# A change to a kernel

A Trainium2 kernel in Tile for eight cores. Each change is traced through the code before it is run; then its result is given, and at the end why.

## The inputs

From the reference program:

~~~python
kernel_name = 'mk_adaln_ffn_d1_seqx_r8_b13512'
~~~

The reference program's inputs, by name, type and shape, before any split over the cores:

~~~text
x: bfloat16 [32, 32, 256]
cond_2048: bfloat16 [32, 256]
L0_cond_coupling: bfloat16 [256, 256]
L0_cond_bias: bfloat16 [256]
L0_ffn_router_w: bfloat16 [256, 32]
L0_ffn_w_gate: bfloat16 [32, 256, 96]
L0_ffn_w_up: bfloat16 [32, 256, 96]
L0_ffn_w_down: bfloat16 [32, 96, 256]
L0_ffn_ws_gate: bfloat16 [256, 512]
L0_ffn_ws_up: bfloat16 [256, 512]
L0_ffn_ws_down: bfloat16 [512, 256]
~~~

## The kernel

This version passes the check below.

~~~python
import concourse.bass as bass
import concourse.tile as tile
from concourse import mybir
from concourse.dve_ops import TENSOR_ADD_SAT, TENSOR_SCALAR_MUL_SAT
F32 = mybir.dt.float32
BF16 = mybir.dt.bfloat16
ALU = mybir.AluOpType
ACT = mybir.ActivationFunctionType
T, NB, H, NJ = 32, 4, 256, 2
DT, EPS, ALPHA, BETA, CLAMP = 0.01, 0.08, 0.7, 0.8, 20.0
SHARD = ("core_a", "core_b", "hbm")
NE, NI, NS = 32, 96, 512
NK = NE * NI // 128
BOUNDS = (0, 8, 16, 24, 32)
def input_shard_spec():
    return {"x": (SHARD, None, None), "cond_2048": (SHARD, None)}
def linear_coefs():
    c = DT * EPS / 2.0
    b = BETA
    keys = ("pi", "Q", "R2", "R3", "R4")
    def comb(*terms):
        return {k: sum(f * v.get(k, 0.0) for f, v in terms) for k in keys}
    pi, Q, R2, R3, R4 = ({k: 1.0} for k in keys)
    p2 = comb((1 - c * b, pi), (c / 200, Q))
    p3 = comb((1, pi), (c / 200, R2), (-c * b, p2))
    p4 = comb((1, pi), (2 * c / 200, R3), (-2 * c * b, p3))
    w = comb((1 / 3, p2), (2 / 3, p3), ((1 - c * b) / 3, p4), (-1 / 3, pi), (c / 200, R4))
    sd2 = comb((-1, pi))
    sd3 = comb((1, Q), (-1, p2))
    sd4 = comb((1 / 3, Q), (-2 / 3, p3))
    sda = comb((1 / 3, R2), (2 / 3, R3), (-2 / 3, p3), (-1 / 3, p4))
    ps = w["R4"]
    w = {k: (v if k == "pi" else v / ps) for k, v in w.items()}
    for r in (sd2, sd3, sd4, sda):
        r["pi"] *= ps
    return dict(sd2=sd2, sd3=sd3, sd4=sd4, sda=sda, w=w), ps
class Feeder:
    def __init__(self):
        self.q = {"pe": [], "act": [], "dve": [], "pool": [], "sp": []}
        self.now = 0
    def add(self, eng, cost, fn, deps=(), front=False):
        item = dict(eng=eng, cost=cost, fn=fn, deps=list(deps), at=None)
        self.q[eng].insert(0 if front else len(self.q[eng]), item)
        return item
    LAG = {"pe": dict(act=8, dve=7, pe=0, pool=8), "act": dict(act=1, dve=4, pe=4, pool=4), "dve": dict(act=2, dve=1, pe=4, pool=2),
           "pool": dict(act=4, dve=4, pe=5, pool=1)}
    def ready(self, item, strict):
        for d in item["deps"]:
            if d["at"] is None or (strict and self.now - d["at"] < self.LAG[d["eng"]][item["eng"]]):
                return False
        return True
    def feed(self, eng, budget, tick=1):
        q = self.q[eng]
        i = 0
        while i < len(q):
            if q[i]["cost"] <= budget and self.ready(q[i], True):
                item = q.pop(i)
                item["fn"]()
                item["at"] = self.now
                budget -= item["cost"]
            elif eng == "pe":
                break
            else:
                i += 1
        self.now += tick
    def drain_one(self, eng):
        q = self.q[eng]
        if q and self.ready(q[0], False):
            item = q.pop(0)
            item["fn"]()
            item["at"] = self.now
            return True
        return False
    def drain(self, engines=("pe", "act", "dve", "pool", "sp")):
        moved = True
        while moved:
            moved = False
            for eng in engines:
                moved = self.drain_one(eng) or moved
        assert len(engines) < 5 or not any(self.q.values()), {k: len(v) for k, v in self.q.items()}
def kernel(tc, ins, outs):
    nc = tc.nc
    out = outs[0]
    x, cond = ins["x"], ins["cond_2048"]
    coup, bias = ins["L0_cond_coupling"], ins["L0_cond_bias"]
    eng = mybir.EngineType
    LC, PS = linear_coefs()
    PLO, PHI = (-CLAMP - ALPHA / BETA) / PS, (CLAMP - ALPHA / BETA) / PS
    with (
        tc.sbuf_pool(name="const", bufs=1) as cp,
        tc.sbuf_pool(name="work", bufs=3) as wp,
        tc.sbuf_pool(name="ffn", bufs=2) as fp,
        tc.tile_pool(name="dram", bufs=2, space=bass.MemoryType.DRAM) as dp,
    ):
        xt = cp.tile([128, H], BF16, name="xt")
        cb = cp.tile([NB, H], BF16, name="cb")
        bb = cp.tile([1, H], BF16, name="bb")
        cr = cp.tile([128, NJ, H], BF16, name="cr")
        nc.sync.dma_start(out=cb[:], in_=cond[:, :])
        nc.scalar.dma_start(out=cr[:], in_=coup[:, :].rearrange("(j m) k -> m j k", m=128))
        nc.sync.dma_start(out=xt[:], in_=x[:, :, :].rearrange("b t h -> t b h"))
        nc.sync.dma_start(out=bb[:], in_=bias[None, :])
        xtl = cp.tile([32, H], BF16, name="xtl")
        xtr = cp.tile([96, H], BF16, name="xtr")
        rwb = cp.tile([128, NJ, NE], BF16, name="rwb")
        wg = cp.tile([128, NJ, NE * NI], BF16, name="wg")
        wu = cp.tile([128, NJ, NE * NI], BF16, name="wu")
        wd = cp.tile([128, NK, H], BF16, name="wd")
        sg_w = cp.tile([128, NJ, NS], BF16, name="sg_w")
        su_w = cp.tile([128, NJ, NS], BF16, name="su_w")
        sd_w = cp.tile([128, 4, H], BF16, name="sd_w")
        nc.sync.dma_start(out=rwb[:], in_=ins["L0_ffn_router_w"][:, :].rearrange("(j p) e -> p j e", p=128))
        nc.sync.dma_start(out=sg_w[:], in_=ins["L0_ffn_ws_gate"][:, :].rearrange("(j p) s -> p j s", p=128))
        nc.sync.dma_start(out=su_w[:], in_=ins["L0_ffn_ws_up"][:, :].rearrange("(j p) s -> p j s", p=128))
        for e0 in (0, 16):
            for w, src in ((wg, "L0_ffn_w_gate"), (wu, "L0_ffn_w_up")):
                for j in range(NJ):
                    nc.sync.dma_start(out=w[:, j, e0 * NI:(e0 + 16) * NI].rearrange("p (e i) -> p e i", i=NI),
                                      in_=ins[src][e0:e0 + 16, j * 128:(j + 1) * 128, :].rearrange("e p i -> p e i"))
        for k0 in (0, NK // 2):
            nc.sync.dma_start(out=wd[:, k0:k0 + NK // 2, :],
                              in_=ins["L0_ffn_w_down"][:, :, :].rearrange("e i h -> (e i) h").rearrange("(k p) h -> p k h", p=128)[:, k0:k0 + NK // 2, :])
        nc.sync.dma_start(out=sd_w[:], in_=ins["L0_ffn_ws_down"][:, :].rearrange("(k p) h -> p k h", p=128))
        for u in range(2):
            nc.sync.dma_start(out=xtl[u * 16:u * 16 + 16, :], in_=x[:, BOUNDS[-2] + u:BOUNDS[-1]:2, :])
        for u in range(6):
            nc.sync.dma_start(out=xtr[u * 16:u * 16 + 16, :], in_=x[:, u:BOUNDS[-2]:6, :])
        CT = cp.tile([128, NJ, H], BF16, name="CT")
        CT23 = cp.tile([128, NJ, H], BF16, name="CT23")
        CT13 = cp.tile([128, NJ, H], BF16, name="CT13")
        ehat = cp.tile([128, T, 3, NJ, NB], F32, name="ehat")
        qtr = cp.tile([128, NJ, BOUNDS[-2] + 1, NB], F32, name="qtr")
        qft = cp.tile([128, NJ, 32], F32, name="qft")
        yT = cp.tile([128, NJ, 96], BF16, name="yT")
        ones = cp.tile([1, 128], BF16, name="ones")
        pb = cp.tile([128, 8], F32, name="pb")
        pb3 = cp.tile([128, 8], F32, name="pb3")
        pi0 = cp.tile([128, 8], F32, name="pi0")
        q0 = cp.tile([128, 8], F32, name="q0")
        warm = cp.tile([128, 1], F32, name="warm")
        ident = cp.tile([128, 128], BF16, name="ident")
        sel = cp.tile([NE, NE * NI], BF16, name="sel")
        cws = [(cp.tile([32, NE], BF16, name=f"cwz{i}"), cp.tile([32, 32], BF16, name=f"cwt{i}")) for i in range(2)]
        q2s = [cp.tile([128, 2, NJ, 128], BF16, name=f"q2{i}") for i in range(3)]
        zer = cp.tile([128, 32], BF16, name="zer")
        Qxs = [cp.tile([128, 8, 4], F32, name=f"Qx{i}") for i in range(2)]
        KF = [cp.tile([128, 8, 4], F32, name=f"KF{i}") for i in range(5)]
        KT = {}
        with tc.psum_pool(name="scan", bufs=1) as sp, tc.manual_schedule(engines={eng.PE, eng.Activation, eng.DVE, eng.Pool}):
            nc.gpsimd.memset(ident[:], 0.0)
            nc.gpsimd.affine_select(out=ident[:], in_=ident[:], compare_op=ALU.not_equal, fill=1.0,
                                    base=0, pattern=[[-1, 128]], channel_multiplier=1)
            nc.vector.memset(warm[:], 0.0)
            nc.scalar.activation(warm[:], warm[:], ACT.Silu)
            nc.vector.memset(zer[:], 0.0)
            nc.vector.memset(ones[:], 1.0)
            for kf, (U, r) in zip(KF, ((200.0, 1.0), (200.0, 1.0), (200.0, 1.0), (200.0 / 3.0, 1.0 / 3.0), (200.0, 2.0 / 3.0))):
                nc.vector.memset(kf[:], 0.0)
                nc.vector.memset(kf[:, :, 0], -r / (3.0 * U ** 3))
                nc.vector.memset(kf[:, :, 2], r / U)
            for qx in Qxs:
                nc.vector.memset(qx[:], 0.0)
            for key, cols in (("pi", ("sd3", "sd4", "sda", "w")), ("Q", ("sd4", "sda", "w"))):
                kt = KT[key] = cp.tile([128, len(cols), 8], F32, name=f"K{key}")
                for i, col in enumerate(cols):
                    nc.vector.memset(kt[:, i, :], LC[col][key])
            for z, _ in cws:
                nc.vector.memset(z[:], 0.0)
            nc.vector.memset(qft[:], 0.0)
            for q2 in q2s:
                nc.vector.memset(q2[:], 0.0)
            R = [[sp.tile([128, 512], F32, name=f"R{i}{b}") for b in range(2)] for i in range(2)]
            for i in range(2):
                for b in range(2):
                    nc.tensor.matmul(R[i][b][:, 0:32], lhsT=ident[:], rhs=zer[:], start=True, stop=True)
            pc = sp.tile([128, 16], BF16, name="lgT")
            for j in range(NJ):
                nc.tensor.transpose(pc[:, j * 4:j * 4 + 4], cb[:, j * 128:(j + 1) * 128], ident[0:4, 0:4])
            nc.vector.tensor_scalar_mul(q0[:], pc[:, 0:8], 200.0)
            T0 = wp.tile([128, 8], BF16, name="Tt")
            nc.scalar.activation(T0[:], q0[:], ACT.Tanh, scale=1.0 / 200.0)
            nc.vector.tensor_scalar(pi0[:], pc[:, 0:8], 1.0 / PS, -ALPHA / BETA / PS, op0=ALU.mult, op1=ALU.add)
            for o in (Qxs[0][:, :, 1:4], R[1][0][:, 0:8], R[1][1][:, 0:32].rearrange("p (e c) -> p e c", c=4)[:, :, 1:4]):
                src = q0[:].unsqueeze(2).broadcast_to((128, 8, 3)) if len(o.shape) == 3 else q0[:]
                nc.vector.tensor_scalar(o, src, 200.0 * CLAMP, -200.0 * CLAMP, op0=ALU.min, op1=ALU.max)
            nc.vector.tensor_scalar(pb[:], pi0[:], LC["sd2"]["pi"], -ALPHA / BETA, op0=ALU.mult, op1=ALU.add)
            nc.vector.tensor_scalar(pb3[:], pi0[:], LC["sd3"]["pi"], -ALPHA / BETA, op0=ALU.mult, op1=ALU.add)
            for jk in range(NJ):
                pT = sp.tile([128, H], BF16, name=f"GU{jk}")
                for jm in range(NJ):
                    nc.tensor.transpose(pT[:, jm * 128:(jm + 1) * 128], cr[:, jm, jk * 128:(jk + 1) * 128], ident[:])
                if jk == 0:
                    nc.vector.tensor_copy(CT[:, jk, :], pT[:])
                else:
                    nc.scalar.copy(CT[:, jk, :], pT[:])
            px = sp.tile([128, NJ, 128], F32, name="O")
            for j in range(NJ):
                nc.tensor.matmul(px[:, j, :], lhsT=xt[:, j * 128:(j + 1) * 128], rhs=ident[:], start=(j == 0), stop=False, skip_group_check=True)
            def add_bias(ta, tb):
                for j in range(NJ):
                    nc.tensor.matmul(px[:, j, ta:tb], lhsT=bb[:, j * 128:(j + 1) * 128], rhs=ones[:, ta:tb], start=False, stop=True, skip_group_check=True)
            add_bias(0, 3 * NB)
            nc.vector.tensor_tensor(KF[0][:, :, 3].rearrange("p (j b) -> p j b", b=NB), px[:, :, 0:NB], pb[:].rearrange("p (j b) -> p j b", b=NB), op=ALU.add)
            def ehat_first(ta, tb, c):
                f = 2.0 / 3.0 if c == 1 else 1.0
                nc.vector.tensor_scalar(ehat[:, ta:tb, c].rearrange("p t j b -> p j t b"),
                                        px[:, :, ta * NB:tb * NB].rearrange("p j (t b) -> p j t b", b=NB), f, -f * ALPHA / BETA, op0=ALU.mult, op1=ALU.add)
            for jk in range(NJ):
                nc.scalar.mul(CT23[:, jk, :], CT[:, jk, :], 2.0 / 3.0)
            fd = Feeder()
            def ehat_item(ta, tb, j):
                def f():
                    nc.vector.tensor_scalar_add(ehat[:, ta:tb, 0, j, :], px[:, j, ta * NB:tb * NB].rearrange("p (t b) -> p t b", b=NB), -ALPHA / BETA)
                return f
            i_x = fd.add("pe", 8, lambda: add_bias(3 * NB, 128))
            i_e = [fd.add("dve", 130, ehat_item(ta, tb, j), [i_x]) for ta, tb in ((3, 10), (10, 18), (18, 25), (25, T)) for j in range(NJ)]
            def ehat_part(ta, tb, c):
                def f():
                    nc.scalar.activation(ehat[:, ta:tb, c], ehat[:, ta:tb, 0], ACT.Copy, scale=2.0 / 3.0 if c == 1 else 1.0)
                return f
            def sel_items(c0, c1):
                fd.add("pool", 1, lambda: nc.gpsimd.memset(sel[:, c0:c1], 1.0))
                for mul, b0 in ((1, 0), (-1, NI - 1)):
                    fd.add("pool", 1, lambda mul=mul, b0=b0: nc.gpsimd.affine_select(
                        out=sel[:, c0:c1], in_=sel[:, c0:c1], compare_op=ALU.is_ge, fill=0.0, base=mul * c0 + b0,
                        pattern=[[mul, c1 - c0]], channel_multiplier=-NI * mul))
            for c0 in range(0, NE * NI, 384):
                sel_items(c0, c0 + 384)
            fd.add("act", 120, lambda: nc.scalar.mul(rwb[:], rwb[:], 0.5))
            for ta, tb in ((3, 7), (7, 12), (12, 17), (17, 22), (22, 27), (27, T)):
                for c in (1, 2):
                    fd.add("act", 240, ehat_part(ta, tb, c), i_e if tb > 25 else i_e[0:2] if tb <= 10 else i_e[0:6])
            def route(NT, rows, lgp, cwz, cwt, tl, late=False):
                st = {}
                def mk(name, shape, dt=F32):
                    st[name] = tl(shape, dt, name)
                    return st[name]
                def r_max():
                    nc.vector.max(mk("m8", [32, 8])[rows, :], lgp()[rows, 0:NE])
                def r_mk():
                    nc.vector.tensor_scalar(mk("mk", [32, NE])[rows, :], lgp()[rows, 0:NE], st["m8"][rows, 3:4], None, op0=ALU.is_ge)
                def r_th():
                    nc.scalar.activation(mk("th", [32, NE])[rows, :], lgp()[rows, 0:NE], ACT.Tanh, bias=st["m8"][rows, 0:1], scale=-1.0)
                def r_dn():
                    nc.vector.tensor_scalar_add(mk("dn", [32, NE])[rows, :], st["th"][rows, :], 1.0)
                def r_dna():
                    nc.scalar.activation(mk("dn", [32, NE])[rows, :], st["th"][rows, :], ACT.Copy, bias=1.0)
                def r_e1():
                    nc.vector.scalar_tensor_tensor(mk("e1", [32, NE])[rows, :], in0=st["th"][rows, :], scalar=-1.0, op0=ALU.add, in1=st["mk"][rows, :], op1=ALU.mult)
                def r_rc(c0=0, c1=NE):
                    rc = mk("rc", [32, NE]) if c0 == 0 else st["rc"]
                    nc.vector.reciprocal(rc[rows, c0:c1], st["dn"][rows, c0:c1])
                def r_rcp(c0):
                    def r_rcq():
                        r_rc(c0, c0 + 8)
                    return r_rcq
                def r_ex():
                    nc.vector.scalar_tensor_tensor(mk("ex", [32, NE])[rows, :], in0=st["th"][rows, :], scalar=-1.0, op0=ALU.add, in1=st["rc"][rows, :], op1=ALU.mult)
                def r_ems():
                    nc.vector.scalar_tensor_tensor(mk("em", [32, NE])[rows, :], in0=lgp()[rows, 0:NE], scalar=st["m8"][rows, 3:4], op0=ALU.is_ge,
                                                   in1=st["ex"][rows, :], op1=ALU.mult, accum_out=mk("ss", [32, 1])[rows, :])
                def r_emu():
                    nc.vector.scalar_tensor_tensor(mk("em", [32, NE])[rows, :], in0=st["e1"][rows, :], scalar=1.0, op0=ALU.mult,
                                                   in1=st["rc"][rows, :], op1=ALU.mult, accum_out=mk("ss", [32, 1])[rows, :])
                def r_cwd():
                    nc.vector.tensor_scalar(cwz[rows, :], st["em"][rows, :], st["rs"][rows, :], None, op0=ALU.mult)
                def r_rs():
                    nc.vector.reciprocal(mk("rs", [32, 1])[rows, :], st["ss"][rows, :])
                def r_cw():
                    nc.scalar.activation(cwz[rows, :], st["em"][rows, :], ACT.Copy, scale=st["rs"][rows, :])
                def r_tr():
                    nc.vector.transpose(cwt[:], cwz[:])
                if late:
                    return [r_max, r_mk, r_th, r_dn, r_e1, r_rc, r_emu, r_rs, r_cwd, r_tr]
                return [("dve", r_max), ("act", r_th), ("act", r_dna), *[("dve", r_rcp(c0)) for c0 in range(0, NE, 8)],
                        ("dve", r_ex), ("dve", r_ems),
                        ("dve", r_rs), ("act", r_cw), ("dve", r_tr)]
            def mm_logits(dst, q2, part):
                for j in range(NJ):
                    nc.tensor.matmul(dst, lhsT=q2[:, part, j, :], rhs=rwb[:, j, :], start=(part == 0 and j == 0), stop=(part == 1 and j == NJ - 1))
            def mm_bcast(dst, cwt, i, NT):
                k = TILES[i][1]
                nc.tensor.matmul(dst, lhsT=sel[:, k * 128:(k + 1) * 128], rhs=cwt[:, 0:NT], start=True, stop=True)
            def mm_gu(G, U, kind, i, cols, qbc):
                for dst, we, ws in ((G, wg, sg_w), (U, wu, su_w)):
                    for j in range(NJ):
                        w = (we if kind == "e" else ws)[:, j, i * 128:(i + 1) * 128]
                        nc.tensor.matmul(dst[:, cols], lhsT=w, rhs=qbc[j], start=(j == 0), stop=(j == NJ - 1))
            TILES = [("s", k) for k in range(4)] + [("e", 3 * g + m) for m in range(3) for g in range(8)]
            def chunk(c):
                t0, t1 = BOUNDS[c], BOUNDS[c + 1]
                NT = (t1 - t0) * NB
                tok = slice(t0 * NB, t1 * NB)
                rows = slice(0, NT)
                q2 = q2s[c % 2]
                qbc = [q2[:, 0, j, 0:NT] for j in range(NJ)]
                qsrc = qtr[:, :, t0 + 1:t1 + 1, :].rearrange("p j t b -> p j (t b)")
                cwz, cwt = cws[c % 2]
                st = {}
                def conv_hi():
                    nc.scalar.activation(q2[:, 0, :, 0:NT], qsrc, ACT.Copy, scale=1.0 / 200.0)
                def conv_lo():
                    nc.vector.scalar_tensor_tensor(q2[:, 1, :, 0:NT], in0=qsrc, scalar=1.0 / 200.0, op0=ALU.mult, in1=q2[:, 0, :, 0:NT], op1=ALU.subtract)
                i_conv = [fd.add("act", 200, conv_hi)]
                i_lo = fd.add("dve", 130, conv_lo, i_conv)
                def logits():
                    st["lg"] = sp.tile([128, 512], F32, name="lgT")
                    for part in range(2):
                        mm_logits(st["lg"][:, 0:NE], q2, part)
                def bcast(m, h):
                    def f():
                        if m % 2 == 0 and h == 0:
                            cbp.append(sp.tile([128, 512], F32, name=("lgT", "GU0")[m // 2]))
                        c0 = m % 2 * 256
                        for k in range(h * 4, h * 4 + 4):
                            mm_bcast(cbp[m // 2][:, c0 + k * NT:c0 + (k + 1) * NT], cwt, 4 + 8 * m + k, NT)
                    return f
                def bevac(m):
                    def f():
                        nc.scalar.copy(cbc[:, m * 8 * NT:(m + 1) * 8 * NT], cbp[m // 2][:, m % 2 * 256:m % 2 * 256 + 8 * NT])
                    return f
                NG = 4
                n = len(TILES) // NG
                groups = [TILES[i * n:(i + 1) * n] for i in range(NG)]
                gs = [{} for _ in range(NG)]
                cbp = []
                cbc = fp.tile([128, NK * NT], BF16, name="cbc")
                hu, hw = (fp.tile([128, len(TILES) * NT], BF16, name=nm) for nm in ("huc", "hwc"))
                def gu(gi, slot):
                    def f():
                        if slot == 0:
                            gs[gi]["GU"] = sp.tile([128, 512], F32, name=f"GU{gi % 2}")
                        mm_gu(gs[gi]["GU"], gs[gi]["GU"][:, 256:512], *groups[gi][slot], slice(slot * NT, (slot + 1) * NT), qbc)
                    return f
                def silu(gi):
                    def f():
                        gs[gi]["sg"] = fp.tile([128, 256], BF16, name="sg", bufs=8)
                        nc.scalar.activation(gs[gi]["sg"][:, 0:n * NT], gs[gi]["GU"][:, 0:n * NT], ACT.Silu)
                    return f
                def cpu(gi):
                    def f():
                        gs[gi]["ub"] = fp.tile([128, 256], BF16, name="ub", bufs=8)
                        nc.scalar.copy(gs[gi]["ub"][:, 0:n * NT], gs[gi]["GU"][:, 256:256 + n * NT])
                    return f
                def mulh(gi):
                    def f():
                        nc.gpsimd.tensor_tensor(hu[:, gi * n * NT:(gi + 1) * n * NT], gs[gi]["sg"][:, 0:n * NT], gs[gi]["ub"][:, 0:n * NT], op=ALU.mult)
                    return f
                def mulc(i0, i1, e):
                    def f():
                        e.tensor_tensor(hw[:, i0 * NT:i1 * NT], hu[:, i0 * NT:i1 * NT], cbc[:, (i0 - 4) * NT:(i1 - 4) * NT], op=ALU.mult)
                    return f
                def down(i0, i1):
                    def f():
                        for i in range(i0, i1):
                            if i == 0:
                                st["O"] = sp.tile([128, NJ, NT], F32, name="O")
                            kind, k = TILES[i]
                            w, h = (wd, hw) if kind == "e" else (sd_w, hu)
                            for j in range(NJ):
                                nc.tensor.matmul(st["O"][:, j, :], lhsT=w[:, k, j * 128:(j + 1) * 128], rhs=h[:, i * NT:(i + 1) * NT],
                                                 start=(i == 0 and j == 0), stop=(i == len(TILES) - 1), skip_group_check=True)
                    return f
                ig0 = [fd.add("pe", 4, gu(0, s_), i_conv) for s_ in range(3)]
                p = fd.add("pe", 4, logits, [i_lo])
                ig0 += [fd.add("pe", 4, gu(0, s_), i_conv) for s_ in range(3, n)]
                for e_, r in route(NT, rows, lambda: st["lg"], cwz, cwt, lambda sh, dt, nm: fp.tile(sh, dt, name=nm)):
                    p = fd.add(e_, dict(dve=dict(r_rs=80, r_ems=165, r_max=105, r_tr=105, r_ex=105, r_rcq=120)[r.__name__] if e_ == "dve" else 0, act=150, pool=1)[e_], r, [p])
                i_cw = p
                su = []
                for gi in range(NG):
                    ig = ig0 if gi == 0 else [fd.add("pe", 4, gu(gi, s_), i_conv + (su[gi - 2] if gi >= 2 else [])) for s_ in range(n)]
                    su.append([fd.add("act", 50 + 27 * NT * n // 32, silu(gi), ig), fd.add("act", 50 + 27 * NT * n // 32, cpu(gi), ig)])
                i_h = [fd.add("pool", 2, mulh(gi), su[gi]) for gi in range(NG)]
                for i0 in (0, 2):
                    fd.add("pe", 4, down(i0, i0 + 2), i_h[0:1])
                i_b = [fd.add("act", 270, bevac(m), [fd.add("pe", 4, bcast(m, h), [i_cw] + su[2]) for h in range(2)]) for m in range(3)]
                for i0 in range(4, len(TILES), 4):
                    e_ = "dve" if i0 % 8 == 4 else "pool"
                    i_w = fd.add(e_, 140 if e_ == "dve" else 2, mulc(i0, i0 + 4, nc.vector if e_ == "dve" else nc.gpsimd),
                                 [i_b[(i0 - 4) // 8], i_h[i0 // n], i_h[(i0 + 3) // n]])
                    for i1 in (i0, i0 + 2):
                        p = fd.add("pe", 4, down(i1, i1 + 2), [i_w])
                def evac(ta, tb):
                    def f():
                        nc.scalar.copy(yT[:].rearrange("p j (u b v) -> p j u b v", b=NB, v=4)[:, :, ta % 6:ta % 6 + tb - ta, :, ta // 6],
                                       st["O"][:, :, (ta - t0) * NB:(tb - t0) * NB].rearrange("p j (u b) -> p j u b", b=NB))
                    return f
                cut = (t0 // 6 + 1) * 6
                for ta, tb in ((t0, cut), (cut, t1)):
                    fd.add("act", 150, evac(ta, tb), [p])
            def A(i):
                return R[i][0][:, 0:8]
            def Dx(i):
                return R[i][1][:, 0:32].rearrange("p (e c) -> p e c", c=4)
            def qslot(t):
                if t <= BOUNDS[-2]:
                    return qtr[:, :, t, :]
                u = t - 1 - BOUNDS[-2]
                c = u % 2 * 16 + u // 2
                return qft[:, :, c:c + 13:4]
            def v3(ap):
                return ap.rearrange("p (j b) -> p j b", b=NB)
            def x3(ap):
                return ap.unsqueeze(2).broadcast_to((128, ap.shape[1], 3))
            def mmT(i, b, Tt, W, lo=0, hi=4):
                for jm, jk in ((0, 0), (1, 0), (0, 1), (1, 1))[lo:hi]:
                    rhs = Tt[:, jk * 4:jk * 4 + 4]
                    o = A(i)[:, jm * 4:jm * 4 + 4] if b == 0 else Dx(i)[:, jm * 4:jm * 4 + 4, 1:4]
                    nc.tensor.matmul(o, lhsT=W[:, jk, jm * 128:(jm + 1) * 128], rhs=rhs if b == 0 else x3(rhs),
                                     start=False, stop=True, skip_group_check=True)
            def mmF(i, b, Fx):
                F = Fx[:, :, 3]
                nc.tensor.matmul(A(i) if b == 0 else Dx(i)[:, :, 1:4], lhsT=ident[:], rhs=F if b == 0 else x3(F),
                                 start=False, stop=True, skip_group_check=True)
            def passes(i, Tt, Fx, W, first, m):
                mmT(i, first, Tt, W)
                mmT(i, 1 - first, Tt, W, 0, m)
                mmF(i, first, Fx)
                mmT(i, 1 - first, Tt, W, m, 4)
                mmF(i, 1 - first, Fx)
            def stt(o, in0, sc, in1):
                nc.vector.scalar_tensor_tensor(o, in0=in0, scalar=sc, op0=ALU.mult, in1=in1, op1=ALU.add)
            def clip(o, src):
                nc.vector.tensor_scalar(o, src, 200.0 * CLAMP, -200.0 * CLAMP, op0=ALU.min, op1=ALU.max)
            def seeds(i, src, sc, add):
                for b in (0, 1):
                    if b == 0:
                        stt(A(i), src[:, :, 1], sc, add)
                    else:
                        stt(Dx(i)[:, :, 1:4], src[:, :, 1:4], sc, x3(add))
            def tanh(src, U):
                Tt = wp.tile([128, 8], BF16, name="Tt")
                nc.scalar.activation(Tt[:], src, ACT.Tanh, scale=1.0 / U)
                return Tt
            def cubic(src, kf):
                Fx = wp.tile([128, 8, 4], BF16, name="Fx")
                nc.vector.tensor_tensor_scan(Fx[:].rearrange("p e c -> p (e c)"), src.rearrange("p e c -> p (e c)"),
                                             kf[:].rearrange("p e c -> p (e c)"), 0.0, ALU.mult, ALU.add)
                return Fx
            def w8(name):
                return wp.tile([128, 8], F32, name=name)
            def l0(t, pi):
                m = wp.tile([128, 4, 8], F32, name="L0")
                nc.gpsimd.tensor_tensor(m[:], KT["pi"][:], pi.unsqueeze(1).broadcast_to((128, 4, 8)), op=ALU.mult)
                nc.gpsimd.tensor_tensor(m[:, 0:3, :], m[:, 0:3, :], ehat[:, t].rearrange("p c j b -> p c (j b)"), op=ALU.add)
                return m
            def e1(t):
                return ehat[:, t, 0].rearrange("p j b -> p (j b)")
            L0 = wp.tile([128, 3, 8], F32, name="L0")
            mQ = wp.tile([128, 3, 8], F32, name="mQ")
            L1 = wp.tile([128, 3, 8], F32, name="L1")
            S3 = wp.tile([128, 8], F32, name="S3")
            nc.gpsimd.tensor_tensor(L0[:], KT["pi"][:, 1:4, :], pi0[:].unsqueeze(1).broadcast_to((128, 3, 8)), op=ALU.mult)
            nc.gpsimd.tensor_tensor(mQ[:], KT["Q"][:], Qxs[0][:, :, 1].unsqueeze(1).broadcast_to((128, 3, 8)), op=ALU.mult)
            nc.gpsimd.tensor_tensor(L1[:], mQ[:], L0[:], op=ALU.add)
            nc.vector.tensor_tensor(v3(S3[:]), px[:, :, 0:NB], v3(pb3[:]), op=ALU.add)
            F1 = cubic(Qxs[0][:], KF[0])
            for c in range(1, 3):
                ehat_first(0, 1, c)
            for t in range(T):
                T1 = T0 if t == 0 else tanh(A(0), 200.0)
                Qx = Qxs[t % 2]
                Q = Qx[:, :, 1]
                if t > 0:
                    q = Dx(0)[:, :, 1:4]
                    clip(Qx[:, :, 1:4], q)
                    clip(A(1), q[:, :, 0])
                    clip(Dx(1)[:, :, 1:4], q)
                    F1 = cubic(Qx[:], KF[t % 2])
                if t > 0:
                    nc.scalar.copy(qslot(t), v3(Q))
                fd.feed("act", 400 if t else 0)
                if t == T - 1:
                    q2t = q2s[2]
                    i_hi = fd.add("act", 100, lambda: nc.scalar.activation(q2t[:, 0, :, 0:32], qft[:], ACT.Copy, scale=1.0 / 200.0), front=True)
                    fd.add("dve", 140, lambda: nc.vector.scalar_tensor_tensor(
                        q2t[:, 1, :, 0:32], in0=qft[:], scalar=1.0 / 200.0, op0=ALU.mult, in1=q2t[:, 0, :, 0:32], op1=ALU.subtract), [i_hi], front=True)
                if t in BOUNDS[1:-1]:
                    chunk(BOUNDS.index(t) - 1)
                if t > 0:
                    mQ = wp.tile([128, 3, 8], F32, name="mQ")
                    nc.vector.tensor_tensor(mQ[:], KT["Q"][:], Q.unsqueeze(1).broadcast_to((128, 3, 8)), op=ALU.mult)
                seeds(0, Qx, LC["sd3"]["Q"], S3[:] if t == 0 else L0[:, 0, :])
                if t > 0:
                    L1 = wp.tile([128, 3, 8], F32, name="L1")
                    nc.vector.tensor_tensor(L1[:], mQ[:], L0[:, 1:4, :], op=ALU.add)
                else:
                    nc.vector.tensor_tensor(L1[:, 0:2, :], L1[:, 0:2, :], ehat[:, 0, 1:3].rearrange("p c j b -> p c (j b)"), op=ALU.add)
                fd.feed("dve", 80 if t else 0)
                fd.feed("pool", 2)
                passes(1, T1, F1, CT, 0, 2)
                fd.feed("pe", 12 if t else 0)
                T2 = tanh(A(1), 200.0)
                if t == 0:
                    nc.scalar.mul(CT13[:, 0, :], CT[:, 0, :], 1.0 / 3.0)
                fd.feed("act", 500 if t else 0)
                F2 = cubic(Dx(1), KF[2])
                L2 = [w8(f"L2{i}") for i in range(2)]
                stt(L2[0][:], Dx(1)[:, :, 1], LC["sda"]["R2"], L1[:, 1, :])
                stt(L2[1][:], Dx(1)[:, :, 1], LC["w"]["R2"], L1[:, 2, :])
                stt(A(1), A(1), LC["sd4"]["R2"], L1[:, 0, :])
                stt(Dx(1)[:, :, 1:4], Dx(1)[:, :, 1:4], LC["sd4"]["R2"], x3(L1[:, 0, :]))
                fd.feed("dve", 120, 2)
                if t == 0:
                    for c in range(3):
                        ehat_first(1, 3, c)
                passes(0, T2, F2, CT, 0, 1)
                fd.feed("pe", 11 if t else 0)
                fd.feed("pool", 2, 0)
                T3 = tanh(A(0), 200.0)
                if t == 0:
                    nc.scalar.mul(CT13[:, 1, :], CT[:, 1, :], 1.0 / 3.0)
                fd.feed("act", 500 if t else 0)
                F3 = cubic(Dx(0), KF[4])
                R3 = Dx(0)
                w3 = w8("w3")
                stt(w3[:], Dx(0)[:, :, 1], LC["w"]["R3"], L2[1][:])
                stt(A(0), A(0), LC["sda"]["R3"], L2[0][:])
                stt(Dx(0)[:, :, 1:4], R3[:, :, 1:4], LC["sda"]["R3"], x3(L2[0][:]))
                fd.feed("dve", 165, 2)
                passes(1, T3, F3, CT23, 0, 1)
                fd.feed("pe", 4 if t % 8 >= 6 else 0)
                mmT(0, 0, T3, CT23)
                mmT(0, 1, T3, CT23)
                mmF(0, 1, F3)
                fd.feed("pool", 1, 0)
                T4 = tanh(A(1), 200.0 / 3.0)
                fd.feed("act", 500)
                F4 = cubic(Dx(1), KF[3])
                if t < T - 1:
                    pn = w8("pn")
                    nc.vector.custom_op(TENSOR_ADD_SAT, out=pn[:], in0=Dx(1)[:, :, 1], in1=w3[:], s0=PHI, s1=PLO)
                    fd.feed("dve", 165)
                    stt(KF[(t + 1) % 2][:, :, 3], pn[:], LC["sd2"]["pi"], e1(t + 1))
                    L0 = l0(t + 1, pn[:])
                mmT(0, 1, T4, CT13)
                mmF(0, 0, F3)
                mmF(0, 1, F4)
                mmT(0, 0, T4, CT13)
                mmF(0, 0, F4)
                fd.feed("pe", 13)
            t0 = BOUNDS[-2]
            NT = (T - t0) * NB
            rows = slice(0, NT)
            q2 = q2s[2]
            last = slice(NT - 13, NT, 4)
            D0 = v3(Dx(0)[:, :, 1])
            nc.vector.custom_op(TENSOR_SCALAR_MUL_SAT, out=q2[:, 0, :, last], in0=D0, s0=1.0 / 200.0, s1=1.0, imm2=CLAMP)
            nc.vector.custom_op(TENSOR_SCALAR_MUL_SAT, out=qft[:, :, last], in0=D0, s0=1.0 / 200.0, s1=1.0, imm2=CLAMP)
            nc.vector.tensor_tensor(q2[:, 1, :, last], qft[:, :, last], q2[:, 0, :, last], op=ALU.subtract)
            print("left", {k: len(v) for k, v in fd.q.items()})
            fd.drain(("act", "dve", "pool"))
            print("left", {k: len(v) for k, v in fd.q.items()})
            qbc = [q2[:, 0, j, 0:NT] for j in range(NJ)]
            GR = (0, 12, 22, 28)
            hu, hw = (cp.tile([128, len(TILES) * NT], BF16, name=nm) for nm in ("hu", "hw"))
            def bank(name):
                return sp.tile([128, 512], F32, name=name)
            def tail_gu(G, U, i0, i1):
                for i in range(i0, i1):
                    mm_gu(G, U, *TILES[i], slice((i - i0) * NT, (i - i0 + 1) * NT), qbc)
            def tail_sg(G, i0, i1):
                sg = fp.tile([128, 512], BF16, name="sgl")
                nc.scalar.activation(sg[:, 0:(i1 - i0) * NT], G[:, 0:(i1 - i0) * NT], ACT.Silu)
                return sg
            def tail_u(U, i0, i1):
                ub = fp.tile([128, 512], BF16, name="ubl")
                nc.scalar.copy(ub[:, 0:(i1 - i0) * NT], U[:, 0:(i1 - i0) * NT])
                return ub
            def tail_h(sg, U, i0, i1):
                nc.vector.tensor_tensor(hu[:, i0 * NT:i1 * NT], sg[:, 0:(i1 - i0) * NT], U[:, 0:(i1 - i0) * NT], op=ALU.mult)
            def tail_bc(B, i0, i1):
                for i in range(i0, i1):
                    mm_bcast(B[:, (i - i0) * NT:(i - i0 + 1) * NT], cwt, i, NT)
            def tail_w(B, i0, i1, b0):
                nc.vector.tensor_tensor(hw[:, i0 * NT:i1 * NT], hu[:, i0 * NT:i1 * NT], B[:, (i0 - b0) * NT:(i1 - b0) * NT], op=ALU.mult)
            def tail_down(dst, i0, i1):
                for i in range(i0, i1):
                    w, h = (wd, hw) if TILES[i][0] == "e" else (sd_w, hu)
                    for j in range(NJ):
                        nc.tensor.matmul(dst[:, j * NT:(j + 1) * NT], lhsT=w[:, TILES[i][1], j * 128:(j + 1) * 128], rhs=h[:, i * NT:(i + 1) * NT],
                                         start=(i == 0 and j == 0), stop=True, skip_group_check=True)
            lg = bank("lgT")
            for part in range(2):
                mm_logits(lg[:, 0:NE], q2, part)
            cwz, cwt = cws[1]
            for r in route(NT, rows, lambda: lg, cwz, cwt, lambda sh, dt, nm: fp.tile(sh, dt, name=nm), late=True):
                r()
            (G0, U0), (G1, U1) = R
            tail_gu(G0, U0, *GR[0:2])
            sg0 = tail_sg(G0, *GR[0:2])
            ub0 = tail_u(U0, *GR[0:2])
            tail_h(sg0, ub0, *GR[0:2])
            tail_gu(G1, U1, *GR[1:3])
            sg1 = tail_sg(G1, *GR[1:3])
            ub1 = tail_u(U1, *GR[1:3])
            G2, U2 = bank("GU0"), bank("GU1")
            tail_gu(G2, U2, *GR[2:4])
            sg2 = tail_sg(G2, *GR[2:4])
            B0, B1, B2 = bank("lgT"), G0, U0
            tail_bc(B0, 4, 12)
            tail_bc(B1, 12, 20)
            tail_bc(B2, 20, 28)
            fd.drain()
            tail_w(B0, 4, 12, 4)
            tail_h(sg1, ub1, *GR[1:3])
            tail_w(B1, 12, 20, 12)
            tail_h(sg2, U2, *GR[2:4])
            tail_w(B2, 20, 22, 20)
            tail_w(B2, 22, 28, 20)
            O, Z = G1, G2
            tail_down(O, 0, 4)
            NTE = BOUNDS[-2] * NB
            res1 = cp.tile([128, H], BF16, name="res1")
            po = U1[:].bitcast(BF16)
            for j in range(NJ):
                nc.tensor.transpose(po[0:NTE, j * 128:(j + 1) * 128], yT[:, j, :], ident[:])
            nc.vector.tensor_tensor(res1[0:NTE, :], po[0:NTE, 0:H], xtr[:], op=ALU.add)
            tail_down(O, 4, 22)
            yr = cp.tile([128, NJ * NT], BF16, name="yr")
            nc.scalar.copy(yr[:], O[:, 0:NJ * NT])
            nc.tensor.matmul(Z[0:NT, 0:H], lhsT=ident[0:NT, 0:NT], rhs=xtl[:], start=True, stop=False, skip_group_check=True)
            for i in range(22, 28):
                nc.tensor.matmul(Z[0:NT, 0:H], lhsT=hw[:, i * NT:(i + 1) * NT], rhs=wd[:, TILES[i][1], :], start=False, stop=True, skip_group_check=True)
            for j in range(NJ):
                nc.tensor.matmul(Z[0:NT, j * 128:(j + 1) * 128], lhsT=yr[:, j * NT:(j + 1) * NT], rhs=ident[:], start=False, stop=True, skip_group_check=True)
            res2 = cp.tile([32, H], BF16, name="res2")
            nc.vector.tensor_copy(res2[:, 0:128], Z[0:NT, 0:128])
            nc.scalar.copy(res2[:, 128:H], Z[0:NT, 128:H])
        every1 = cp.tile([128, 6 * H], BF16, name="every1")
        every2 = cp.tile([128, 2 * H], BF16, name="every2")
        for every, src, u, dst in ((every1, res1[0:NTE, :], 6, out[:, 0:t0, :]), (every2, res2[:], 2, out[:, t0:T, :])):
            with tc.collective(replica_groups=[list(range(8))], shared_outs=[every[:]], sems=1) as cc:
                (recv,) = cc.sems
                inc = cc.remote_dma_broadcast_einops(every[:], src, remote_sem=recv, repeat="R (u p) f -> S (R p) (u f)", sizes=dict(u=u))
                cc.wait_inc(recv, inc, acquire=[every[:]])
            nc.sync.dma_start(out=dst.rearrange("r (v u) h -> r v (u h)", u=u), in_=every[:])
~~~

## The check

Each version is built for the chip and then run in the instruction-level simulator with its race detector on. The run must end, and the outputs must be finite and agree with the reference within bounds. A version can fail by a data race, a semaphore race, a deadlock, NaN or inf, wrong values, a read of memory that it has not written, or a refusal by the build. The simulator fills memory that was never written with NaN and refuses most reads of bytes that still belong to an earlier tile. Tile gives a tile its slot at its first write; tiles of one tag take their slots in the order in which the code first writes them, while other ready work may be reordered; a deadlock over slots is found when the kernel is built.

## Change 1, to the kernel above

~~~diff
--- before.py
+++ after.py
@@ -139,8 +139,9 @@
         q0 = cp.tile([128, 8], F32, name="q0")
         warm = cp.tile([128, 1], F32, name="warm")
         ident = cp.tile([128, 128], BF16, name="ident")
-        sel = cp.tile([NE, NE * NI], BF16, name="sel")
-        cws = [(cp.tile([32, NE], BF16, name=f"cwz{i}"), cp.tile([32, 32], BF16, name=f"cwt{i}")) for i in range(2)]
+        sel = cp.tile([128, NE * NI], BF16, name="sel")
+        one = cp.tile([128, 192], BF16, name="one")
+        cws = [(cp.tile([32, NE], BF16, name=f"cwz{i}"), cp.tile([128, 32], BF16, name=f"cwt{i}")) for i in range(2)]
         q2s = [cp.tile([128, 2, NJ, 128], BF16, name=f"q2{i}") for i in range(3)]
         zer = cp.tile([128, 32], BF16, name="zer")
         Qxs = [cp.tile([128, 8, 4], F32, name=f"Qx{i}") for i in range(2)]
@@ -164,8 +165,9 @@
                 kt = KT[key] = cp.tile([128, len(cols), 8], F32, name=f"K{key}")
                 for i, col in enumerate(cols):
                     nc.vector.memset(kt[:, i, :], LC[col][key])
-            for z, _ in cws:
+            for z, zt in cws:
                 nc.vector.memset(z[:], 0.0)
+                nc.vector.memset(zt[:], 0.0)
             nc.vector.memset(qft[:], 0.0)
             for q2 in q2s:
                 nc.vector.memset(q2[:], 0.0)
@@ -218,14 +220,13 @@
                 def f():
                     nc.scalar.activation(ehat[:, ta:tb, c], ehat[:, ta:tb, 0], ACT.Copy, scale=2.0 / 3.0 if c == 1 else 1.0)
                 return f
-            def sel_items(c0, c1):
-                fd.add("pool", 1, lambda: nc.gpsimd.memset(sel[:, c0:c1], 1.0))
-                for mul, b0 in ((1, 0), (-1, NI - 1)):
-                    fd.add("pool", 1, lambda mul=mul, b0=b0: nc.gpsimd.affine_select(
-                        out=sel[:, c0:c1], in_=sel[:, c0:c1], compare_op=ALU.is_ge, fill=0.0, base=mul * c0 + b0,
-                        pattern=[[mul, c1 - c0]], channel_multiplier=-NI * mul))
-            for c0 in range(0, NE * NI, 384):
-                sel_items(c0, c0 + 384)
+            def sel_item(c0, c1, mul, b0, src):
+                fd.add("pool", 1, lambda: nc.gpsimd.affine_select(out=sel[:, c0:c1], in_=src, compare_op=ALU.is_ge, fill=0.0, base=mul * c0 + b0,
+                                                                  pattern=[[mul, c1 - c0]], channel_multiplier=-NI * mul))
+            fd.add("pool", 1, lambda: nc.gpsimd.memset(one[:], 1.0))
+            for c0 in range(0, NE * NI, 192):
+                sel_item(c0, c0 + 192, 1, 0, one[:])
+                sel_item(c0, c0 + 192, -1, NI - 1, sel[:, c0:c0 + 192])
             fd.add("act", 120, lambda: nc.scalar.mul(rwb[:], rwb[:], 0.5))
             for ta, tb in ((3, 7), (7, 12), (12, 17), (17, 22), (22, 27), (27, T)):
                 for c in (1, 2):
@@ -269,7 +270,7 @@
                 def r_cw():
                     nc.scalar.activation(cwz[rows, :], st["em"][rows, :], ACT.Copy, scale=st["rs"][rows, :])
                 def r_tr():
-                    nc.vector.transpose(cwt[:], cwz[:])
+                    nc.vector.transpose(cwt[0:32, :], cwz[:])
                 if late:
                     return [r_max, r_mk, r_th, r_dn, r_e1, r_rc, r_emu, r_rs, r_cwd, r_tr]
                 return [("dve", r_max), ("act", r_th), ("act", r_dna), *[("dve", r_rcp(c0)) for c0 in range(0, NE, 8)],
@@ -606,18 +607,18 @@
             tail_w(B0, 4, 12, 4)
             tail_h(sg1, ub1, *GR[1:3])
             tail_w(B1, 12, 20, 12)
-            tail_h(sg2, U2, *GR[2:4])
-            tail_w(B2, 20, 22, 20)
-            tail_w(B2, 22, 28, 20)
-            O, Z = G1, G2
-            tail_down(O, 0, 4)
             NTE = BOUNDS[-2] * NB
             res1 = cp.tile([128, H], BF16, name="res1")
             po = U1[:].bitcast(BF16)
+            O, Z = G1, G2
+            tail_down(O, 0, 12)
             for j in range(NJ):
                 nc.tensor.transpose(po[0:NTE, j * 128:(j + 1) * 128], yT[:, j, :], ident[:])
+            tail_h(sg2, U2, *GR[2:4])
             nc.vector.tensor_tensor(res1[0:NTE, :], po[0:NTE, 0:H], xtr[:], op=ALU.add)
-            tail_down(O, 4, 22)
+            tail_w(B2, 20, 22, 20)
+            tail_w(B2, 22, 28, 20)
+            tail_down(O, 12, 22)
             yr = cp.tile([128, NJ * NT], BF16, name="yr")
             nc.scalar.copy(yr[:], O[:, 0:NJ * NT])
             nc.tensor.matmul(Z[0:NT, 0:H], lhsT=ident[0:NT, 0:NT], rhs=xtl[:], start=True, stop=False, skip_group_check=True)
~~~

### Trace

1. The diff in order.
 - Hunk 1: `sel` grows from 32 to 128 partitions, a new `one` [128,192] BF16 appears, and `cwt0`/`cwt1` grow from 32 to 128 partitions.
 - Hunk 2: a DVE memset of each whole `cwt`.
 - Hunk 3: `sel` is now built by one Pool memset of `one` and 16 pairs of `affine_select` on 192 columns. It was 8 triples on 384.
 - Hunk 4: the transpose writes `cwt[0:32, :]`.
 - Hunk 5: the tail is reordered. `tail_down(O, 0, 12)` and the `yT` transposes move ahead of `tail_h(sg2, U2, ...)`, the `res1` add comes before both `tail_w(B2, ...)`, and `tail_down(O, 12, 22)` follows. Banks: G1 (O), U1 (`po`), U2 (tag GU1), U0 (B2), G2 (Z).

2. Space. Partitions do not change the bytes reserved per partition: `sel` stays at 6144 B and each `cwt` at 64 B. `one` adds 384 B. The large weights `wg`, `wu`, `wd` take 12288 B each, so the growth is negligible.

3. Values of `sel`. The first select keeps `in_=one` where `c0 + x - 96*p >= 0` and otherwise writes 0. The second keeps where `-c0 + 95 - x + 96*p >= 0`.
 - First trip, c0=0: columns 0..191. Partition 0 passes the first test everywhere and the second for x<=95. Partition 1 passes the first from x=96 and the second for x<=191. Partition 2 fails the first everywhere. Each one is right.
 - Middle trip, c0=1536: partition 16 gets columns 1536..1631 and partition 17 gets 1632..1727.
 - Last trip, c0=2880: partition 30 gets 2880..2975 and partition 31 gets 2976..3071. Partition 32 needs column>=3072, so it gets 0.
 - Partitions 32..127 are therefore written, and written zero. The 16 blocks of 192 cover all 3072 columns.

4. Could the closures capture a loop variable late? `sel_item(c0, c1, mul, b0, src)` takes each value as a parameter, so its lambda binds that call's values. The slice `sel[:, c0:c0 + 192]` is formed at the call. The second select works in place, as the `ident` construction does, with input and output of the same shape and both in SBUF. GpSimd touches no PSUM here.

5. Is `one` written before its first read? The memset is the first item added to the Pool queue. `feed` walks from index 0, and at t=0 `fd.feed("pool", 2)` issues the memset and then the first select. The later reads are traced after the write, so Tile orders them. Each Q7 core also reads only its own 16 partitions of what it wrote.

6. Does all of `sel` get emitted before a broadcast reads it? The broadcast items have no Feeder dependency on `sel`, so this rests on counting.
 - The queue holds 1 + 32 = 33 items of cost 1. Each step feeds 2 + 2 + 1 = 5, and the t=0 calls carry no `if t` guard.
 - After t=5, 30 have gone, and t=6 issues the last three. `chunk(0)` adds its items at t=8. The first `mm_bcast` comes later still, behind `i_cw` and `su[2]`.
 - The write thus precedes the read in trace order, and Tile inserts the wait.
 - The old 24 items ended in t=4. In both versions the Pool queue is empty at t=8, and `now` advances by fixed ticks. The emission order of the chunk items, and what is left for `drain`, therefore does not move.

7. Contraction over 128 rows. `mm_bcast` passes `lhsT=sel[:, k*128:(k+1)*128]` and `rhs=cwt[:, 0:NT]`. Both now have 128 partitions starting at 0, and the output is [128, NT].
 - Are rows 32..127 of `cwt` finite? `nc.vector.memset(zt[:], 0.0)` writes all 128 rows before the scan, and only rows 0..31 are rewritten later by `nc.vector.transpose(cwt[0:32, :], cwz[:])`, a 32×32 block.
 - The extra products are 0*0, so the sum equals the old one and no NaN enters.
 - The memset and the transpose overlap on DVE, and Tile records the write-after-write.

8. Reuse of `cwt`. Chunks 0 and 2 use `cws[0]`; chunk 1 and the tail use `cws[1]`. A later transpose writes a subset of what an earlier matmul read, and access tracking sees that overlap. No other line addresses `cwt`; `tail_bc` reaches it through `mm_bcast`.

9. Tail: operands of `tail_down(O, 0, 12)`. Tiles 0..3 are shared and read `hu[0:4*NT]`, written by `tail_h(sg0, ub0, 0, 12)`. Tiles 4..11 read `hw`, written by `tail_w(B0, 4, 12, 4)`. Both writers are above it in the text. O is G1, whose gate values were read by `tail_sg(G1, ...)` into `sg1` earlier, so overwriting is a tracked write-after-read.

10. Does splitting the O group at 12, with transposes between, break accumulation?
 - `start` is true only for i=0, j=0. By the Trainium skill's page on PSUM that clears the bits of the whole bank over the written quadrants. The j=1 columns then find clear bits and overwrite, and later tiles add.
 - The transposes write `po`, which is U1 and another bank, so their clearing does not reach O.
 - `tail_down(O, 12, 22)` begins with i=12, never starts a new group, and tiles 0..21 are each added once.

11. Operands of the second part. `hw` 12..19 comes from `tail_w(B1, 12, 20, 12)`. `hw` 20..21 comes from `tail_w(B2, 20, 22, 20)`, reading `hu` that `tail_h(sg1, ub1, 12, 22)` wrote. `hw` 22..27 needs `hu` from `tail_h(sg2, U2, 22, 28)`, which precedes `tail_w(B2, 22, 28, 20)`. The Z matmuls read it last. All names (`NTE`, `res1`, `po`, `O`, `Z`) are assigned before use.

12. `po` and `yT`. U1's last reader is `tail_u(U1, ...)`, earlier. `yT`'s evacuations are emitted no later than `fd.drain()`, which remains above. The bitcast bank is [128,1024] BF16, and the transposes use rows 0..95, columns 0..255. The `res1` add takes one PSUM input and `xtr` in SBUF, both starting at partition 0, and writes the 96 rows that the broadcast sends.

13. Can the new order deadlock? DVE: `tail_w(B1)`, `tail_h(sg2)`, `res1`, `tail_w(B2)` twice. PE: `tail_down` 0..11, transposes, `tail_down` 12..21, Z. The `res1` add waits for the transposes, which sit behind tiles 0..11. Those need only `tail_w(B0)`, earlier on DVE. The second down waits for `tail_w(B2)`, which needs nothing later on PE. There is no cycle.

14. Bank conflicts. While DVE reads U2, U1 or U0, PE writes G1 or U1; the one shared bank is U1, where the add depends on the transposes. Z is G2, read before by `tail_sg(G2, ...)`. No new PSUM tile is requested, so slot order is unchanged.

15. Weighing. No fault was found. The riskiest new access is the 128-row read of `cwt` and `sel`. It is closed by `nc.vector.memset(zt[:], 0.0)` and by the selects that write zeros beyond partition 31, all emitted by t=6. The forecast is that the version passes.

Verdict before the run: it passes the check (chance of passing: 95 in 100).

### Result

The version passed the check.

## Why change 1 passed

A near version produced NaN or inf:

~~~text
concourse.bass_interp.WorkerFailure: Worker process crashed during simulation: 1 (exit code 1), 2 (exit code 1), 3 (exit code 1), 4 (exit code 1), 5 (exit code 1), 6 (exit code 1), 7 (exit code 1), 8 (exit code 1)
Worker 1 raised bass_rust.NonfiniteError: R11_225 has 41 nan elements, 0.16682942708333331%
(The other workers' errors are in this exception's `raised`, and on stderr.)
~~~

From that version to this one:

~~~diff
--- before.py
+++ after.py
@@ -611,12 +611,12 @@
             res1 = cp.tile([128, H], BF16, name="res1")
             po = U1[:].bitcast(BF16)
-            tail_h(sg2, U2, *GR[2:4])
-            tail_w(B2, 20, 22, 20)
-            tail_w(B2, 22, 28, 20)
-            nc.vector.tensor_tensor(res1[0:NTE, :], po[0:NTE, 0:H], xtr[:], op=ALU.add)
             O, Z = G1, G2
             tail_down(O, 0, 12)
             for j in range(NJ):
                 nc.tensor.transpose(po[0:NTE, j * 128:(j + 1) * 128], yT[:, j, :], ident[:])
+            tail_h(sg2, U2, *GR[2:4])
+            nc.vector.tensor_tensor(res1[0:NTE, :], po[0:NTE, 0:H], xtr[:], op=ALU.add)
+            tail_w(B2, 20, 22, 20)
+            tail_w(B2, 22, 28, 20)
             tail_down(O, 12, 22)
             yr = cp.tile([128, NJ * NT], BF16, name="yr")
~~~

The break is the order around `po`, an alias of bank U1, which holds the up projection of `tail_gu(G1, U1, *GR[1:3])` until the transposes overwrite the part that the add reads. The version keeps `nc.tensor.transpose(po[0:NTE, ...], yT[:, j, :], ident[:])` in the text above the add into `res1`. Tile orders accesses by the order in which they are traced, so the add waits for the transposes.

In the near version the add stood above the transposes. It was then ordered after the old fp32 writes of U1 and read them as BF16; the later transposes had only to wait for that read. A finite fp32 word split into two BF16 halves can have a low half with all exponent bits set and a nonzero fraction, which is a NaN.

The message names `R11_225`: `R11` is the name given to `R[1][1]`, which the tail unpacks as `U1` and which `po` aliases. 41 NaN at 0.1668 % means 24576 elements, which is 96 × 256, the shape of the add's operand `po[0:NTE, 0:H]`. The count also suits the cause: 12288 low halves, about one in 256 with that exponent, gives about 48. The tile, the shape and the moved line all point to this add's read of `po`. The rule comes from the code and Tile's trace-order tracking.

The wider `cwt` read is kept finite by `nc.vector.memset(zt[:], 0.0)`, and the extra rows of `sel` are zero; a version without that memset was not run.

On a chip. No chip run of this version is shown, and a pass in the simulator leaves that open.

The trace in hindsight. The forecast was right. Steps 13 and 14 carry the deciding point: "the add depends on the transposes". They state it in passing; step 15 named the `cwt` read as riskiest, although the add's place after the transposes was the fragile one.

Step 13 is false in "need only `tail_w(B0)`": tiles 0..3 need `hu` from `tail_h(sg0, ub0, ...)`, and O being G1 also needs `tail_sg(G1, ...)` done. Both are traced earlier, so no cycle follows.

Step 14 is false in "PE writes G1 or U1": once `tail_w(B2, 20, 22, 20)` is done, the first Z matmul may write G2 while DVE reads U0. The banks differ. The pass settles, for the simulator, the padded contraction and the split O group.

To carry over. When a reorder moves a read of a reused PSUM bank through an alias, check that the writes meant for it still come first in the text: Tile will otherwise order the read after the bank's previous contents without complaint.
